# A change to a kernel

A Trainium2 kernel in raw Bass. Each change is traced through the code before it is run; then its result is given, and at the end why.

## The inputs

From the reference program:

~~~python
kernel_name = 'mk_seq_postln_d1_jaxref_r8_20e676'
_drawn_inputs = setup_inputs
def setup_inputs(seed: int=0):
    np.random.seed(seed)
    _w = jnp.asarray
    def _L0_attn_setup():
        import jax, jax.numpy as jnp
        import numpy as np
        N_HEAD = 32
        ROPE_BASE = 10000.0
        def _rope_cos_sin(T, n_elem, dtype):
            theta = 1.0 / ROPE_BASE ** (jnp.arange(0, n_elem, 2, dtype=dtype) / n_elem)
            seq_idx = jnp.arange(T, dtype=dtype)
            idx_theta = jnp.outer(seq_idx, theta)
            idx_theta2 = jnp.concatenate([idx_theta, idx_theta], axis=-1)
            return (jnp.cos(idx_theta2), jnp.sin(idx_theta2))
        def _apply_rope(x, cos, sin):
            d2 = x.shape[-1] // 2
            rot = jnp.concatenate([-x[..., d2:], x[..., :d2]], axis=-1)
            return x * cos + rot * sin
        key = jax.random.key(seed)
        k1, k2, k3, k4 = jax.random.split(key, 4)
        B, T, C = (1, 256, 512)
        s_in = 1.0 / np.sqrt(C)
        return {'x': jax.random.normal(k1, (B, T, C), jnp.float32), 'w_attn': jax.random.normal(k2, (3 * C, C), jnp.float32) * s_in, 'w_proj': jax.random.normal(k3, (C, C), jnp.float32) * s_in, 'adapter_wte': jax.random.normal(k4, (10, C), jnp.float32), 'gating': jnp.ones((1,), jnp.float32)}
    _L0_attn_in = _L0_attn_setup()
    def _L0_ffn_setup():
        import jax, jax.numpy as jnp
        import numpy as np
        TOP_K = 2
        SCALING = 32.0 / 64.0
        key = jax.random.key(seed)
        ks = jax.random.split(key, 6)
        Bsz, S, Din, Dout, R, E = (4, 256, 512, 512, 64, 16)
        x = jax.random.normal(ks[0], (Bsz, S, Din), dtype=jnp.float32)
        base_w = jax.random.normal(ks[1], (Dout, Din), dtype=jnp.float32) * 0.02
        base_b = jax.random.normal(ks[2], (Dout,), dtype=jnp.float32) * 0.02
        A = jax.random.normal(ks[3], (R, Din), dtype=jnp.float32) * (1.0 / np.sqrt(Din))
        B = jax.random.normal(ks[4], (E, Dout, R), dtype=jnp.float32) * 0.02
        router_w = jax.random.normal(ks[5], (E, Din), dtype=jnp.float32) * 0.02
        return {'x': x, 'base_w': base_w, 'base_b': base_b, 'A': A, 'B': B, 'router_w': router_w}
    _L0_ffn_in = _L0_ffn_setup()
    _d = {'L0_attn_x': _L0_attn_in['x'], 'L0_attn_w_attn': _L0_attn_in['w_attn'], 'L0_attn_w_proj': _L0_attn_in['w_proj'], 'L0_attn_adapter_wte': _L0_attn_in['adapter_wte'], 'L0_attn_gating': _L0_attn_in['gating'], 'L0_ffn_base_w': _L0_ffn_in['base_w'], 'L0_ffn_base_b': _L0_ffn_in['base_b'], 'L0_ffn_A': _L0_ffn_in['A'], 'L0_ffn_B': _L0_ffn_in['B'], 'L0_ffn_router_w': _L0_ffn_in['router_w']}
    _x0 = _d['L0_attn_x']
    _d['L0_attn_x'] = jax.random.normal(jax.random.fold_in(jax.random.key(seed), 1), (2, 1024, 512), dtype=_x0.dtype)
    del _x0
    return _d
def setup_inputs(seed=0):
    import zlib
    import numpy as np
    out = dict(_drawn_inputs(seed))
    spreads = {}
    factors = {'L0_ffn_base_b': 3.179}
    for name, (base, spread) in spreads.items():
        noise = np.random.default_rng([zlib.crc32(name.encode()), seed]).standard_normal(out[name].shape)
        drawn = base * np.exp(spread * noise) if base else spread * noise
        out[name] = jnp.asarray(drawn.astype(out[name].dtype))
    for name, factor in factors.items():
        out[name] = (out[name] * factor).astype(out[name].dtype)
    return out
~~~

## The kernel

This version passes the check below. Parts that the changes do not touch are left out, as marked.

~~~python
from contextlib import ExitStack
import concourse.bass as bass
from concourse import mybir
F32 = mybir.dt.float32
F32R = mybir.dt.float32r
I32 = mybir.dt.int32
ALU = mybir.AluOpType
ACT = mybir.ActivationFunctionType
AX = mybir.AxisListType
NB, T, C, H = 2, 1024, 512, 32
HD = C // H
J = 10
E, R = 16, 64
P = 128
CC = C // P
TT = 512
NTT = T // TT
BANK = 512
HG = 4
GB = H // HG
G = NB * GB
QT = T // P
PARTS = 2
TERMS = [(0, 0), (1, 0), (0, 1)]
KR = len(TERMS) * HD
KX = KR + 2
HALF = P // 2
NEG = -3.0e38
VW = 32
# ... lines 30 to 34 left out
MAX_BANKS = [
    [(0, 0, 1), (2, 0, 3)],
    [(1, 0, 2), (5, 4, 2)],
    [(3, 0, 4)],
    [(4, 0, 4)],
    [(4, 4, 1), (6, 4, 3)],
    [(5, 0, 4)],
    [(6, 0, 4)],
    [(7, 0, 4)],
# ... lines 44 to 49 stand in the diff
CHUNKS = G // 2
STEPS = [(0, 0), (0, 3), (0, 1), (0, 2)] + [(1, kb) for kb in (0, 7, 1, 6, 2, 5, 3, 4)]
NS = len(STEPS)
LAST_STEP = [max(n for n in range(NS) if STEPS[n][0] == hf) for hf in range(2)]
SCORE_BANKS = HG * NS
SCORE_BUFS, MAX_BUFS, PT_BUFS = 3, 4, 6
DIAGONAL = [n for n in range(NS) if STEPS[n][1] // 4 == STEPS[n][0]]
def queries(st):
    hf, kb = STEPS[st]
    return max(hf * BANK, kb * P), (hf + 1) * BANK
def width(st):
# ... lines 61 to 70 stand in the diff
assert COPY_AT[0] + SCORE_BUFS <= VALUES_AT[LAST_STEP[0] + 1]
assert COPY_AT[1] - SCORE_BANKS + SCORE_BUFS <= VALUES_AT[0] and COPY_AT[0] < SCORE_BANKS <= COPY_AT[1]
LAST_VALUES_AT = [15, 21, 27, 31, 36, 39, 41, 42, 45, 48, 49, 50]
LAST_COPY_AT = [32, 58]
def values_at(g):
    return LAST_VALUES_AT if g == G - 1 else VALUES_AT
def copy_at(g):
    return LAST_COPY_AT if g == G - 1 else COPY_AT
SLOTS = NMX + 1
def place_slots():
    first, calc_at, rows_at, slot, tiles = [], None, None, 0, 0
    for c in range(SCORE_BANKS):
        first.append(slot)
        for _ in range(PAIRS_AT.count(c)):
            if tiles == NMX - LEAD:
                calc_at = slot
            if tiles == NMX - LEAD + ROWS_LAG:
                rows_at = slot
                slot += 1
            slot, tiles = slot + 2, tiles + 2
    assert slot == SLOTS and tiles == NMX
    return first + [SLOTS], calc_at, rows_at
FIRST, CALC_AT, ROWS_AT = place_slots()
def max_tile(slot):
    n = LEAD + slot - (ROWS_AT < slot)
    return 1 + n // NMX, n % NMX
def held(g, slot):
    return g + (1 if slot == ROWS_AT else max_tile(slot)[0]) < G
PRO = NMX + 1 + LEAD
USE0 = [PRO]
for _g in range(G):
    USE0.append(USE0[-1] + sum(held(_g, n) for n in range(SLOTS)))
# ... lines 103 to 108 stand in the diff
LATE_ROTATE = (22, 26)
LATE_BANKS = [6, 7, 0, 1]
KEEP_CHUNKS = [3, 5, 8, 11]
KEEP_PAIRS = [23, 28]
LEAD_FIRST = 3
LEAD_CHUNKS = [2]
# ... lines 115 to 132 left out
LOADS = 2 * (len(runs(0)) + len(runs(1)))
SOFT_ORDER = [(0, 0), (1, 0), (0, 1), (2, 0), (1, 1), (3, 0), (2, 1), (3, 1)]
SOFT_STEPS = (1, 4)
SOFT_TILE = 4 * sum(SOFT_STEPS)
def soft_before(a_, part_):
    return sum(SOFT_STEPS[p_] for _, p_ in SOFT_ORDER[:SOFT_ORDER.index((a_, part_))])
def first_slots(c):
    return min(FIRST[c], max(0, 2 * ((c - LEAD_CHUNKS[-1] - 2) // 2)))
# ... lines 141 to 148 left out
def build(nc, d):
    with ExitStack() as ctx:
        def sem(name):
            return ctx.enter_context(nc.semaphore(name))
        def psum(name, cols, dt=F32):
            return ctx.enter_context(nc.psum_tensor(name, [P, cols], dt))
        def sb(stack, name, shape, dt=F32):
            return stack.enter_context(nc.sbuf_tensor(name, shape, dt))
        q_parts = nc.dram_tensor("q_parts", (NB * H, PARTS, HD, T), F32, kind="Internal").ap()
        dens = nc.dram_tensor("dens", (2, HG, T), F32, kind="Internal").ap()
        k_parts = nc.dram_tensor("k_parts", (NB * H, PARTS, HD, T), F32, kind="Internal").ap()
        ident = sb(ctx, "ident", [P, P])
        ones = sb(ctx, "ones", [4 * QT, P], F32R)
        cmask = sb(ctx, "cmask", [P, BANK])
        mx = [sb(ctx, f"mx{i}", [P, 2, HG, QT]) for i in range(3)]
        mall = sb(ctx, "mall", [P, HG * QT])
        mneg = sb(ctx, "mneg", [P, 2, 2, 2 * QT], F32R)
        mrow = [sb(ctx, f"mrow{i}", [2 * HG * QT, P], F32R) for i in range(3)]
        v_all = sb(ctx, "v_all", [P, G, QT, HG * HD])
        y_all = sb(ctx, "y_all", [P, CC, NB * T])
        with ExitStack() as a:
            cs = sb(a, "cs", [P, 2, T])
# ... lines 171 to 196 left out
        bc = ctx.enter_context(ExitStack())
        wph = sb(bc, "wph", [P, CC, C], F32R)
        wpl = sb(bc, "wpl", [P, CC, C], F32R)
        arh = sb(bc, "arh", [P, CC, R + E], F32R)
        rev = sb(bc, "rev", [P, E])
        hr = [sb(bc, f"hr{i}", [P, R]) for i in range(2)]
        ex = [sb(bc, f"ex{i}", [P, E]) for i in range(2)]
        sm = sb(bc, "sm", [P, 72])
        rt = sb(bc, "rt", [P, 6, E])
        comb = [sb(bc, f"comb{i}", [P, E]) for i in range(2)]
        arl = sb(bc, "arl", [P, CC, R + E], F32R)
        sb(bc, "spare", [P, 688 - 2 * R - 4 * E - 72 - 6 * E - CC * (R + E)])
        qs, ks = [None] * 3, [None] * 3
        for i in range(3):
            qs[i] = sb(bc, f"qs{i}", [P, 2, T], F32R)
            ks[i] = sb(bc, f"ks{i}", [P, 2, T], F32R)
        vb = [sb(bc, f"vb{i}", [P, QT, HG, VW]) for i in range(2)]
        yts = sb(bc, "yts", [P, T])
        yv = sb(bc, "yv", [P, T])
# ... lines 216 to 221 stand in the diff
            return (flat if flat.dtype == dt else flat.bitcast(dt))[:, i * C:(i + 1) * C]
        yth, ytl = ([rows_of(qs[2], 2 * n + i).rearrange("p (c n) -> p c n", c=CC) for i in range(2)] for n in range(2))
        gth, gtl = (ks[2][:, i].rearrange("p (c n) -> p c n", c=8) for i in range(2))
        gth_end, gtl_end = (qs[2][:, i].rearrange("p (c n) -> p c n", c=8) for i in range(2))
        xth_first, xtl_first = (part_[:, 0:CC] for part_ in (gth, gtl))
# ... lines 227 to 238 left out
        x1, xb = ([v_all[:].rearrange("p g q n -> p (g q n)")[:, (2 * n + i) * C:(2 * n + i + 1) * C] for i in range(2)] for n in range(2))
        wfh, wfl, wbh1 = (buf[:].rearrange("p r t -> p (r t)").rearrange("p (c n) -> p c n", c=CC)
                          for buf in (qs[1], ks[1], ks[0]))
        with ExitStack() as b:
            pt = [sb(b, f"pt{i}", [P, HG, BANK]) for i in range(PT_BUFS)]
# ... lines 244 to 251 left out
            outb = [sb(c, f"outb{i}", [P, C]) for i in range(2)]
        bank = [psum(f"bank{i}", 2 * 512) for i in range(4)]
        def half(i, dt=None):
            return bank[i // 2][:, 512 * (i % 2):512 * (i % 2) + 512]
        def max_out(use):
            if EARLY[1] <= use <= NMX:
# ... lines 258 to 263 stand in the diff
            return not isinstance(value, int) or value > 0
        def apart(eng, value):
            if not isinstance(value, int):
                eng.sem_inc(S("carrier"), 1)
        def S(name):
            if name not in s:
                s[name] = sem(name)
            return s[name]
# ... lines 272 to 281 left out
        v_flat = v_all[:].rearrange("p g q n -> p (g q n)")
# ... lines 283 to 292 left out
        def slot_of(g):
            return 2 * g % 3
        def issue_group(eng, g, slot, done):
            for dst, src, pick in ((qs[slot], q_parts, 0), (ks[slot], k_parts, 1)):
                heads = src[g * HG:(g + 1) * HG].rearrange("(r a) s d t -> a s d r t", a=2)
                for r, n, p0 in runs(pick):
                    for par in range(2):
                        r0 = HALF * par + HD * r
                        eng.dma_start(dst[r0:r0 + HD * n].bitcast(F32),
                                      heads[par, p0:p0 + n].rearrange("s d r t -> (s d) r t")).then_inc(S(done), 16)
        @block.sync
        def _(sp):
# ... lines 305 to 321 left out
            sp.dma_start(cmask[:, BANK - P:], d["cmask"]).then_inc(S("mask_ld"), 16)
            def load_x(b, u, tau, hf):
                sp.wait_ge(S("x_high"), HEAD["x_high"] + 2 * tau + hf)
                sp.wait_ge(S("x_low"), HEAD["x_low"] + 2 * tau + hf)
                sp.dma_start(xs[:], xT_d[:, 2 * hf:2 * hf + 2, b * T + u * TT:b * T + (u + 1) * TT]).then_inc(S("x_ld"), 16)
# ... lines 327 to 334 left out
            def load_group(g):
                if g >= 3:
                    sp.wait_ge(S("score_full"), SCORE_BANKS * (g - 2))
                issue_group(sp, g, slot_of(g), f"qk{g % 3}")
            def load_ones(slots, done):
                sp.wait_ge(S("ones_set"), 1)
                for i in slots:
                    for par in range(2):
                        r0 = HALF * par
# ... lines 344 to 350 stand in the diff
                                 mrow[g % 3][4 * QT * par:4 * QT * (par + 1)].bitcast(F32)).then_inc(S(f"mrow{g % 3}"), 16)
            for b in range(NB):
                for u in range(NTT):
                    tau = NTT * b + u
                    more = tau + 1 < TILES
                    if more:
                        load_x(*divmod(tau + 1, NTT), tau + 1, 0)
                    store_unit(b, u, tau, 0)
                    if tau + 2 < TILES:
                        load_x(*divmod(tau + 1, NTT), tau + 1, 1)
                    store_unit(b, u, tau, 1)
                    if tau + 2 == TILES:
                        load_x(*divmod(tau + 1, NTT), tau + 1, 1)
# ... lines 364 to 371 left out
                    if tau == TILES - 2:
                        sp.wait_ge(S("unit_full"), HEAD["unit_full"] + NU * (tau + 1))
                        load_group(0)
                        load_ones([slot_of(0)], "ones0_ld")
# ... lines 376 to 378 left out
            load_ones([slot_of(1), slot_of(2)], "ones_ld")
# ... lines 380 to 384 left out
            def move_y(g, i):
                r0, q0, a0 = HALF * (g % 2), i * BANK, VW // 2 * i
# ... lines 387 to 389 left out
                for h in range(HG):
                    sp.dma_start(den[VW * h + a0:VW * h + a0 + VW // 2],
                                 yts[VW * h + HD:VW * h + HD + 1, q0:q0 + BANK].rearrange("o (a b) -> o a b", b=T // 32)
# ... lines 393 to 395 left out
                for h in range(HG):
                    sp.dma_start(yv[r0 + HD * h:r0 + HD * h + HD, q0:q0 + BANK], yts[VW * h:VW * h + HD, q0:q0 + BANK]
                                 ).then_inc(S(f"y{i}_moved"), 16)
            def spread_den(g):
                r0 = HALF * (g % 2)
                sp.wait_ge(S("den_inverted"), g + 1)
                if g >= 2:
                    sp.wait_ge(S("den_spread"), 16 * HG * (g - 1))
                sp.dma_start(dens[g % 2].rearrange("h (a b) -> (h a) b", b=T // 32), rden[:]).then_inc(S("den_stored"), 16)
                sp.wait_ge(S("den_stored"), 16 * (g + 1))
                for h in range(HG):
                    sp.dma_start(rspread[r0 + HD * h:r0 + HD * h + HD], dens[g % 2, h].partition_broadcast(HD)
                                 ).then_inc(S("den_spread"), 16)
            def sp_group(g):
                if g + 2 < G:
# ... lines 411 to 422 stand in the diff
                        load_weight(n)
                    sp.wait_ge(S("pv_done"), (G - 1) * NS)
                    load_xin(0, 0)
                    load_xin(1, 1)
                if g > 0:
                    move_y(g - 1, 1)
                    spread_den(g - 1)
                if g + 1 < G:
                    store_max(g + 1, use_of(g, ROWS_AT))
# ... lines 432 to 456 left out
        def _(gp):
# ... lines 458 to 463 left out
            def divide(k, i):
                g, n = 2 * k + 1, 2 * k + i
                q0 = i * BANK
                gp.wait_ge(S("den_spread"), 16 * HG * (g + 1))
                gp.wait_ge(S("y_added"), HEAD["y_added"] + n)
                gp.tensor_tensor(yv[:, q0:q0 + BANK], yv[:, q0:q0 + BANK], rspread[:, q0:q0 + BANK], ALU.mult
                                 ).then_inc(S("y_divided"), 1)
                gp.wait_ge(S("y_divided"), n + 1)
                t0 = (k // CC) * T + q0
                ydst = y_all[:, k % CC, t0:t0 + BANK]
                gp.tensor_tensor(ydst, ydst, yv[:, q0:q0 + BANK], ALU.add).then_inc(S("y_added"), 1)
            def build_v(g):
# ... lines 476 to 478 left out
                gp.tensor_copy(vb[g % 2][:, :, :, 0:HD], v_all[:, g].rearrange("p q (h e) -> p q h e", e=HD)
                               ).then_inc(S("v_built"), 1)
# ... lines 481 to 489 left out
            def split_y(t, m):
                if isinstance(t, int) and t == 0:
                    gp.wait_ge(S("y_added"), HEAD["y_added"] + 2 * CC)
                    gp.wait_ge(S("score_full"), (G - 2) * SCORE_BANKS)
                if ahead(t - 1):
                    gp.wait_ge(S("proj_full"), t - 1)
                    apart(gp, t)
                src = y_all[:, :, bass.ds(t * P, P)]
                gp.tensor_copy(yth[m], src).then_inc(S("y_high"), 1)
# ... lines 499 to 504 stand in the diff
                gp.wait_ge(S("wp_high"), c_ + 1)
                gp.tensor_tensor(wpl[:, c_], wst[0][:, c_], wph[:, c_], ALU.subtract).then_inc(S("wp_low"), 1)
            def gp_group(g):
                if g == G - 2:
                    split_y(0, 0)
                    split_y(1, 1)
# ... lines 511 to 516 stand in the diff
                        gp.affine_select(out=blk, in_=blk, compare_op=ALU.is_ge, fill=0.0, base=0,
                                         pattern=[[0, HG], [1, P]], channel_multiplier=-1).then_inc(S("diag_masked"), 1)
                    if st == LAST_STEP[0] and g + 1 < G:
                        build_v(g + 1)
                    if g >= 2 and g % 2 == 0 and st in DIVIDE_STEPS:
                        divide(g // 2 - 1, DIVIDE_STEPS.index(st))
                    if g == G - 1 and st in SPLIT_Y_STEPS:
                        split_y(2 + SPLIT_Y_STEPS.index(st), SPLIT_Y_STEPS.index(st))
# ... lines 525 to 527 left out
            def add_bias(t, m):
# ... lines 529 to 533 left out
                gp.tensor_tensor(xb[m], x1[m], bias[:], ALU.add).then_inc(S("x1_biased"), 1)
            def expand(t, m):
# ... lines 536 to 539 left out
                gp.tensor_tensor(gbuf[m][:], comb[m][:].unsqueeze(2).to_broadcast([P, E, R]),
                                 hr[m][:].unsqueeze(1).to_broadcast([P, E, R]), ALU.mult).then_inc(S("g_built"), 1)
# ... lines 542 to 553 left out
        def _(act):
# ... lines 555 to 560 left out
            def x_high(tau, m, hf):
                act.wait_ge(S("x_ld"), 16 * (2 * tau + hf))
                act.wait_ge(S("unit_full"), HEAD["unit_full"] + NU * (tau - 1))
                if tau == TILES - 1:
                    act.wait_ge(S("max_full"), EARLY[0])
# ... lines 566 to 574 left out
            def evac(tau, w, out, src):
                act.wait_ge(S("value_full"), NV * tau + w + 1)
                act.copy(out, src).then_inc(S("value_read"), 1)
# ... lines 578 to 589 left out
            for b in range(NB):
                for u in range(NTT):
                    tau = NTT * b + u
                    def v_out(a_):
                        return v_all[:, bass.ds(b * GB, GB), u * 4 + a_, :]
                    def y_out(a_):
                        return y_all[:, :, b * T + u * TT + a_ * P:b * T + u * TT + (a_ + 1) * P]
# ... lines 597 to 643 left out
            def evac_y(g, i):
                act.wait_ge(S("pv_done"), NS * g + LAST_STEP[i] + 1)
                if g > 0:
                    act.wait_ge(S(f"y{i}_moved"), 16 * 2 * HG * g)
                act.copy(yts[:, i * BANK:(i + 1) * BANK], values_out).then_inc(S("y_copied"), 1)
# ... lines 649 to 655 left out
                for c0, nc_ in g_halves(t):
                    act.copy(expanded(t)[0][:, c0:c0 + nc_].rearrange("p c n -> p (c n)"),
                             bank[0][:, c0 * P:(c0 + nc_) * P]).then_inc(S("g_high"), 1)
            def router_exp(t, m):
                act.wait_ge(S("router_neg_max"), t + 1)
# ... lines 661 to 670 stand in the diff
                        evac_y(g - 1, 1)
                    if c == HG and g == 0:
                        for i in range(2):
                            act.wait_ge(S(f"pst{i}"), HEAD[f"pst{i}"] + 16 * 4 * TILES * 2)
                    if g == G - 1 and c == HIGH_X_AT:
                        hi_x(0, 0)
# ... lines 677 to 681 left out
                    act.activation(pt[k % PT_BUFS][:, h, 0:width(st)], half(n % SCORE_BUFS)[:, 0:width(st)],
                                   ACT.Exp, scale=float(HD) ** -0.5).then_inc(S("exp_done"), 1)
            def high_b():
                act.wait_ge(S("cw3_ld"), 16)
                act.wait_ge(S("score_full"), G * SCORE_BANKS)
# ... lines 687 to 707 left out
        def _(ve):
            ve.memset(cmask[:, 0:BANK - P], 0.0).then_inc(S("mask_cleared"), 1)
# ... lines 710 to 737 left out
            for m in range(3):
                ve.memset(mx[m][:], NEG).then_inc(S("max_cleared"), 1)
            def spread_adapter():
# ... lines 741 to 743 left out
                ve.tensor_tensor(avbd[:].rearrange("p a (h e) -> p a h e", e=HD),
                                 half(7)[0:80].rearrange("p (a h e) -> p a h e", a=4, e=HD),
                                 avm[:].unsqueeze(1).unsqueeze(3).to_broadcast([80, 4, 8, HD]), ALU.mult
                                 ).then_inc(S("adapter_v_spread"), 1)
                ve.wait_ge(S("adapter_k_transposed"), 1)
                for hg in range(2):
                    for hf in range(2):
                        i = 2 * hg + hf
                        ve.tensor_tensor(akbd[:, hg, hf],
                                         akm[:].unsqueeze(2).to_broadcast([P, 16, J]),
                                         half(6)[:, 80 * i:80 * i + J].unsqueeze(1).to_broadcast([P, 16, J]),
                                         ALU.mult).then_inc(S("adapter_k_spread"), 1)
            def rotate(tau, u, j):
# ... lines 757 to 767 left out
                ve.tensor_tensor(ro[:, 0], a_, cos, ALU.mult).then_inc(S("unit_read"), 1)
                ve.tensor_tensor(rtmp[0][:], b_, sin, ALU.mult).then_inc(S("unit_read"), 1)
                ve.tensor_tensor(ro[:, 1], b_, cos, ALU.mult).then_inc(S("unit_read"), 1)
                ve.tensor_tensor(rtmp[1][:], a_, sin, ALU.mult).then_inc(S("unit_read"), 1)
                ve.wait_ge(S("unit_read"), HEAD["unit_read"] + 4 * (n + 1))
                ve.tensor_tensor(ro[:, 0], ro[:, 0], rtmp[0][:], ALU.subtract)
                ve.tensor_tensor(ro[:, 1], ro[:, 1], rtmp[1][:], ALU.add).then_inc(S("roped"), 1)
# ... lines 775 to 783 left out
            def soft_scale(tau, a_):
                m, n = 4 * tau + a_, SOFT_TILE * tau + soft_before(a_, 1)
                ve.wait_ge(S("adapter_exp"), m + 1)
                ve.tensor_reduce(asum[:, 1], asb[a_ % 2][:], AX.X, ALU.add).then_inc(S("adapter_step"), 1)
# ... lines 788 to 790 left out
                ve.tensor_scalar(asum[:, 3], asum[:, 2], gate[:, 0:1], None, ALU.mult).then_inc(S("adapter_step"), 1)
                ve.wait_ge(S("adapter_step"), n + 3)
                ve.tensor_tensor(pa[a_][:], asb[a_ % 2][:], asum[:, 3].unsqueeze(2).to_broadcast([P, H, J]),
                                 ALU.mult).then_inc(S("adapter_step"), 1)
            def max_bank(g, w, use):
                pr, par, pieces = max_of(w)
# ... lines 797 to 802 stand in the diff
                    if k0 + nk == qt + 1:
                        last = ve.tensor_tensor_reduce(blk, blk, cmask[:, BANK - nk * P:], 1.0, NEG, ALU.add, ALU.max,
                                                       mx[m][:, 0, h, qt:qt + 1])
                    else:
                        last = ve.tensor_reduce(mx[m][:, 1, h, qt:qt + 1], blk, AX.X, ALU.max)
# ... lines 808 to 814 stand in the diff
                rows = mall[:].rearrange("p (a n) -> p a n", a=2)
                ve.tensor_scalar(mneg[:, :, 0], rows, -1.0, None, ALU.mult).then_inc(S("max_neg_high"), 1)
                ve.wait_ge(S("max_neg_high"), g + 1)
                ve.scalar_tensor_tensor(out=mneg[:, :, 1], in0=rows, scalar=-1.0, in1=mneg[:, :, 0],
                                        op0=ALU.mult, op1=ALU.subtract).then_inc(S("max_negated"), 1)
            def copy_rows(g, use):
                ve.wait_ge(S("max_full"), use + 1)
                ve.tensor_copy(mrow[g % 3][:], max_out(use)[0:2 * HG * QT, 0:P]
                               ).then_inc(S("max_read"), 1)
# ... lines 824 to 859 left out
            def invert(g):
                for i in range(2):
                    ve.wait_ge(S(f"y{i}_moved"), 16 * 2 * HG * (g + 1))
                if g > 0:
                    ve.wait_ge(S("den_stored"), 16 * g)
                ve.reciprocal(rden[:], den[:]).then_inc(S("den_inverted"), 1)
            def ve_group(g):
                for slot in range(SLOTS if g < G - 1 else 0):
                    if slot == CALC_AT and g + 1 < G:
# ... lines 869 to 875 stand in the diff
                    else:
                        n, w = max_tile(slot)
                        max_bank(g + n, w, use_of(g, slot))
            for w in range(LEAD):
                max_bank(1, w, NMX + 1 + w)
            ve.wait_ge(S("value_full"), NV * TILES)
# ... lines 882 to 903 left out
            def lo_g(t):
                for i, (c0, nc_) in enumerate(g_halves(t)):
# ... lines 906 to 908 left out
            def add_residual(t, m):
                ve.wait_ge(S("proj_full"), t + 1)
                ve.wait_ge(S(f"xin{m}"), 16 * ((t >> 1) + 1) if not isinstance(t, int) else 16 * (t // 2 + 1))
                ve.tensor_tensor(xin[m], xin[m], half(PROJ_BANK), ALU.add).then_inc(S("attn_summed"), 1)
            def add_ff(t, m):
                ve.wait_ge(S("ff_full"), t + 1)
                ve.wait_ge(S("x1_biased"), t + 1)
                ve.tensor_tensor(xb[m], xb[m], half(FF_BANK[m]), ALU.add).then_inc(S("ff_summed"), 1)
            def norms(j, m):
# ... lines 918 to 935 left out
                for c_, src, _, _ in work:
                    last = ve.bn_stats(sm[:, 16 + 6 * c_:22 + 6 * c_], src)
                link(last, alone=True)
                for c_, _, _, _ in work:
# ... lines 940 to 942 left out
                link(ve.tensor_scalar(v, var, EPS, None, ALU.add))
                link(ve.tensor_scalar(y.bitcast(I32), v.bitcast(I32), -0.5, float(0x5F3759DF), ALU.mult, ALU.add))
                if not sure and j == NTC + 2:
                    link(ve.tensor_scalar(sm[:, 38:39], v, -0.5, None, ALU.mult))
                    for _ in range(NEWTON):
                        link(ve.scalar_tensor_tensor(out=u, in0=y, scalar=sm[:, 38:39], in1=y, op0=ALU.mult, op1=ALU.mult))
                        link(ve.scalar_tensor_tensor(out=y, in0=u, scalar=1.5, in1=y, op0=ALU.add, op1=ALU.mult))
                for _ in range(NEWTON if sure or j < NTC + 2 else 0):
                    link(ve.tensor_tensor(u, y, y, ALU.mult))
                    link(ve.scalar_tensor_tensor(out=u, in0=u, scalar=-0.5, in1=v, op0=ALU.mult, op1=ALU.mult))
                    link(ve.scalar_tensor_tensor(out=y, in0=u, scalar=1.5, in1=y, op0=ALU.add, op1=ALU.mult))
                for c_, src, out, done in work:
# ... lines 955 to 959 left out
                    elif sure or j >= 5:
                        ve.wait_ge(S(f"ost{1 - m}"), 16 * ((j - 3) >> 1))
                    ve.tensor_scalar(out, src, sm[:, 28 + 2 * c_:29 + 2 * c_], sm[:, 34 + c_:35 + c_],
                                     ALU.subtract, ALU.mult).then_inc(S(done), 1)
            def route(t, m):
# ... lines 965 to 977 left out
                ve.tensor_scalar(sm[:, 8 + o:9 + o], top[:, 0:1], -1.0, None, ALU.mult).then_inc(S("router_neg_max"), 1)
# ... lines 979 to 984 left out
                link(ve.scalar_tensor_tensor(out=rt[:, 0], in0=e_, scalar=big[:, 0:1], in1=rev[:],
                                             op0=ALU.is_equal, op1=ALU.mult))
# ... lines 987 to 991 left out
                link(ve.scalar_tensor_tensor(out=rt[:, 2], in0=rt[:, 1], scalar=-2.0, in1=e_, op0=ALU.mult, op1=ALU.add))
                sync()
                link(ve.scalar_tensor_tensor(out=rt[:, 3], in0=rt[:, 2], scalar=big[:, 1:2], in1=rev[:],
                                             op0=ALU.is_equal, op1=ALU.mult))
# ... lines 996 to 998 left out
                link(ve.scalar_tensor_tensor(out=rt[:, 4], in0=rt[:, 3], scalar=sm[:, 65:66], in1=rt[:, 1],
                                             op0=ALU.is_equal, op1=ALU.add))
                sync()
                link(ve.tensor_tensor(rt[:, 5], rt[:, 4], e_, ALU.mult))
                link(ve.tensor_tensor(sm[:, 66:67], big[:, 0:1], big[:, 1:2], ALU.add))
                sync()
                link(ve.scalar_tensor_tensor(out=sm[:, 67:68], in0=sm[:, 9 + o:10 + o], scalar=1e-6, in1=sm[:, 66:67],
                                             op0=ALU.mult, op1=ALU.add))
# ... lines 1007 to 1011 left out
                ve.tensor_scalar(comb[m][:], rt[:, 5], sm[:, 68:69], 0.5, ALU.mult, ALU.mult).then_inc(S("combine"), 1)
                if isinstance(t, int):
                    assert step[0] == 13 * (t + 1)
            ve.wait_ge(S("score_full"), (G - 1) * SCORE_BANKS)
# ... lines 1016 to 1055 left out
        def _(pe):
            pe.nop().then_inc(S("unit_full"), HEAD["unit_full"])
            pe.wait_ge(S("mask_cleared"), 1)
            for _ in range(WARM_UP):
                pe.matmul(half(7)[:, 0:BANK - P], cmask[:, 0:P], cmask[:, 0:BANK - P], start=True, stop=True)
            def adapter():
                pe.wait_ge(S("adapter_low"), 1)
                for i, (piece, bk) in enumerate(((W_K, 6), (W_V, 7))):
# ... lines 1064 to 1114 left out
            def a_scores(tau, a_):
# ... lines 1116 to 1120 left out
                if tau + 2 >= TILES and a_ < 2:
                    pe.wait_ge(S("max_read"), EARLY[tau + 2 - TILES])
# ... lines 1123 to 1127 left out
            def a_trans(tau, a_, w):
                out = v_use(tau, w)
                pe.wait_ge(S("adapter_step"), SOFT_TILE * tau + soft_before(a_, 1) + SOFT_STEPS[1])
                src = pa[a_][:].rearrange("p h j -> p (h j)")
                for i in range(4):
                    last = pe.transpose(out[0:80, i * P:(i + 1) * P], src[:, 80 * i:80 * i + 80], ident[:])
# ... lines 1134 to 1140 left out
            def free_bank(use):
                if use < EARLY[1]:
                    if use >= 2:
                        pe.wait_ge(S("max_read"), use - 1)
                elif use < NMX + 1:
                    n = use - EARLY[1]
                    if n >= MAX_BUFS:
                        pe.wait_ge(S("max_read"), use - MAX_BUFS + 1)
                    elif LATE_BANKS[n] < 2:
# ... lines 1150 to 1157 stand in the diff
                (_, kb), (q0, q1) = STEPS[st], queries(st)
                if c == 0:
                    pe.wait_ge(S(f"mrow{g % 3}"), 32 * (g // 3 + 1))
                if g == 0 and c == 0:
                    pe.wait_ge(S("ones0_ld"), 16 * 2)
                if g == 1 and c == 0:
                    pe.wait_ge(S("ones_ld"), 16 * 4)
                n = g * SCORE_BANKS + c
                if n >= SCORE_BUFS:
                    pe.wait_ge(S("exp_done"), n + 1 - SCORE_BUFS)
                r0 = HALF * (h % 2)
                pe.matmul(half(n % SCORE_BUFS)[:, 0:q1 - q0], ks[slot_of(g)][r0:r0 + KX, h // 2, kb * P:(kb + 1) * P],
                          qs[slot_of(g)][r0:r0 + KX, h // 2, q0:q1], start=True, stop=True).then_inc(S("score_full"), 1)
            def max_scores(g, w, use, slot):
# ... lines 1172 to 1177 stand in the diff
                    col += nk * P
                last.then_inc(S("max_full"), 1)
            def group_max(g, w, use):
                if w == 0:
                    pe.wait_ge(S(f"qk{g % 3}"), 16 * LOADS * (g // 3 + 1))
                max_scores(g, w, use, slot_of(g))
            def keep_on(out, n=BANK):
                pe.matmul(out[:, 0:n], ident[:], cmask[:, 0:n], start=True, stop=True)
            def trans_rows(g, use):
                out = free_bank(use)
# ... lines 1188 to 1190 left out
                pe.transpose(out[0:2 * HG * QT, 0:P], mneg[:].rearrange("p a s n -> p (a s n)").bitcast(F32),
                             ident[:]).then_inc(S("max_full"), 1)
            early = [0]
            def early_max():
                w = early[0]
                if w == 0:
                    pe.wait_ge(S("qk_early"), 16 * LOADS)
                if w == EARLY[0]:
                    pe.wait_ge(S("qk0"), 16 * LOADS)
                for n in range(2):
                    if w in (0, *EARLY):
                        before = 4 * (TILES - 2 + (0, *EARLY).index(w)) - 1 + n
                        pe.wait_ge(S("adapter_shifted"), HEAD["adapter_shifted"] + before)
                    max_scores(0, w + n, w + n, 1 if w < EARLY[0] else slot_of(0))
# ... lines 1205 to 1264 left out
            def weighted(g, st):
                (hf, kb), (q0, q1) = STEPS[st], queries(st)
                if st == 0:
                    pe.wait_ge(S("v_built"), g + 1)
                if st == 0 and g > 0:
                    pe.wait_ge(S("y_copied"), 2 * g)
                if st == LAST_STEP[0] + 1:
                    pe.wait_ge(S("y_copied"), 2 * g + 1)
                if st in DIAGONAL:
                    pe.wait_ge(S("diag_masked"), 8 * g + DIAGONAL.index(st) + 1)
                else:
                    pe.wait_ge(S("exp_done"), g * SCORE_BANKS + HG * (st + 1))
                src = pt[(NS * g + st) % PT_BUFS]
                for h in range(HG):
                    last = pe.matmul(values_out[VW * h:VW * h + VW, q0 - hf * BANK:], vb[g % 2][:, kb, h, :],
                                     src[:, h, 0:q1 - q0], start=(kb == 0), stop=(st == LAST_STEP[hf]))
                last.then_inc(S("pv_done"), 1)
            def pe_group(g):
                slots = FIRST if g else [first_slots(c) for c in range(SCORE_BANKS)] + [SLOTS]
                for c in range(SCORE_BANKS):
                    if g == 0 and c in LEAD_CHUNKS:
                        for w in range(2):
                            w += 2 * (LEAD_FIRST + LEAD_CHUNKS.index(c))
                            group_max(1, w, NMX + 1 + w)
                    for slot in range(slots[c], slots[c + 1]):
                        if not held(g, slot) or g == G - 1:
                            continue
                        if slot == ROWS_AT:
                            trans_rows(g + 1, use_of(g, slot))
                        else:
                            n, w = max_tile(slot)
                            if g == 0 and c in KEEP_PAIRS and slot == slots[c]:
                                keep_on(free_bank(use_of(g, slot)), 2 * P)
                            group_max(g + n, w, use_of(g, slot))
# ... lines 1299 to 1303 left out
                    if g > 0 and c + SCORE_BANKS in values_at(g - 1):
                        weighted(g - 1, values_at(g - 1).index(c + SCORE_BANKS))
                    if c in values_at(g):
                        weighted(g, values_at(g).index(c))
            pe.wait_ge(S("unit_read"), HEAD["unit_read"] + 4 * NU * TILES)
            pe.wait_ge(S("value_read"), HEAD["value_read"] + NV * TILES)
            for w in range(2 * LEAD_FIRST):
                if w == MAX_BUFS:
                    keep_on(half(SCORE_BUFS - 1))
                group_max(1, w, NMX + 1 + w)
            keep_on(half(SCORE_BUFS - 1))
            def proj(t, m, parts=range(CC)):
                if 0 in parts:
                    pe.wait_ge(S("y_low"), t + 1)
# ... lines 1318 to 1324 stand in the diff
                for c_ in parts:
                    last = three(pe, half(PROJ_BANK), yth[m][:, c_], ytl[m][:, c_], wph[:, c_], wpl[:, c_], c_ == 0, c_ == CC - 1)
                if CC - 1 in parts:
                    last.then_inc(S("proj_full"), 1)
            def t_x(t, m):
                pe.wait_ge(S("x1_built"), t + 1)
# ... lines 1331 to 1335 left out
            def ar(t, m, parts=range(CC)):
# ... lines 1337 to 1343 left out
                if isinstance(t, int) and t == 1:
                    pe.wait_ge(S("exp_done"), G * SCORE_BANKS)
# ... lines 1346 to 1352 left out
            def first_tiles(c):
                if c == X_AT:
                    t_x(0, 0)
                if c in ROUTER_AT:
                    half_ = ROUTER_AT.index(c)
                    ar(0, 0, range(2 * half_, 2 * half_ + 2))
                for t in range(2):
                    if c in PROJ_AT[t]:
                        proj(t, t, [PROJ_AT[t].index(c)])
            for g in range(G):
                pe_group(g)
            for st in range(NS):
                if st == NS - 1:
                    t_x(1, 1)
                if values_at(G - 1)[st] >= SCORE_BANKS:
                    weighted(G - 1, st)
            proj(2, 0)
            def t_g(t, m):
# ... lines 1371 to 1373 left out
                else:
                    pe.wait_ge(S("exp_done"), G * SCORE_BANKS)
# ... lines 1376 to 1379 left out
            def base(t, m):
                if ahead(t - 1):
                    pe.wait_ge(S("ff_summed"), t - 1)
                elif isinstance(t, int) and t == 0:
# ... lines 1384 to 1400 left out
            def pe_c(j, m):
# ... lines 1402 to 1414 left out
                if sure or 1 <= j <= NTC:
                    base(j - 1, 1 - m)
# ... lines 1417 to 1419 left out
def constants():
    import numpy as np
    theta = np.float32(1.0) / np.power(np.float32(10000.0), (np.arange(0, HD, 2, dtype=np.float32) / np.float32(HD)))
    angle = np.outer(np.arange(T, dtype=np.float32), theta.astype(np.float32)).astype(np.float32)
# ... lines 1424 to 1426 left out
    return {
# ... lines 1428 to 1431 left out
        "cmask": np.where(p[None, :] <= p[:, None], 0.0, NEG).astype(np.float32),
        "rev": np.ascontiguousarray(np.broadcast_to(np.arange(E, 0, -1, dtype=np.float32), (P, E))),
    }
def kernel(L0_attn_x, L0_attn_w_attn, L0_attn_w_proj, L0_attn_adapter_wte, L0_attn_gating, L0_ffn_base_w,
# ... lines 1436 to 1439 left out
    x = np.asarray(L0_attn_x).reshape(NB * T, C)
    w = np.asarray(L0_attn_w_attn)
    qk = w[:2 * C].reshape(2, 2, 16, 2, 8, C).transpose(0, 1, 3, 2, 4, 5).reshape(2 * C, C)
    arrays = {
        "x": x,
        "xT": x.T,
        "w_attnT": np.concatenate([qk, w[2 * C:]]).T,
        "w_projT": np.asarray(L0_attn_w_proj).T,
        "adapterT": np.asarray(L0_attn_adapter_wte).T,
        "gating": np.asarray(L0_attn_gating),
        "base_wT": np.asarray(L0_ffn_base_w).T,
        "base_b": np.asarray(L0_ffn_base_b),
        "arT": np.concatenate([np.asarray(L0_ffn_A), np.asarray(L0_ffn_router_w)]).T,
# ... lines 1453 to 1457 left out
    d = {k: nc.dram_tensor("in_" + k, v.shape, mybir.dt.from_np(v.dtype), kind="ExternalInput").ap() for k, v in arrays.items()}
    d["out"] = nc.dram_tensor("out", (NB * T, C), F32, kind="ExternalOutput").ap()
    build(nc, d)
    r = run_bass_kernel_spmd(nc, [{"in_" + k: v for k, v in arrays.items()}], core_ids=[0])
    return r.results[0]["out"].reshape(NB, T, C)
~~~

## The check

Each version is built for the chip and then run in the instruction-level simulator with its race detector on. The run must end, and the outputs must be finite and agree with the reference within bounds. A version can fail by a data race, a semaphore race, a deadlock, NaN or inf, wrong values, a read of memory that it has not written, or a refusal by the build. The simulator fills memory that was never written with NaN and refuses most reads of bytes that still belong to an earlier tile.

## Change 1, to the kernel above

~~~diff
--- before.py
+++ after.py
@@ -44,6 +44,12 @@
     [(7, 4, 4)],
 ]
 NMB = len(MAX_BANKS)
+JOINED, EXCESS = 7, 8
+BANK_ORDER = [[0, 1, 2, 3, EXCESS, 4, 5, 6, JOINED], [EXCESS, 0, 1, 2, 3, 4, 5, 6, JOINED]]
+EXCESS_FROM = 4
+EXCESS_LAG = 1
+EXCESS_AT = [2, 5, 17, 27]
+NEGATE_STEP = 8
 NMX = HG * NMB
 LEAD = 8
 ROWS_LAG = 2
@@ -61,10 +67,17 @@
     return queries(st)[1] - queries(st)[0]
 def max_of(w):
     pr, r = divmod(w, 2 * NMB)
-    return pr, r % 2, MAX_BANKS[r // 2]
-VALUES_AT = [13, 17, 19, 22, 26, 33, 37, 42, 44, 48, 51, 57]
-COPY_AT = [23, 58]
-PAIRS_AT = [0, 2, 6, 7, 11, 13, 16, 18, 22, 23, 26, 28, 31, 33, 37, 41, 42, 46]
+    return pr, r % 2, MAX_BANKS[BANK_ORDER[pr][r // 2]]
+def bank_of(w):
+    pr, r = divmod(w, 2 * NMB)
+    return BANK_ORDER[pr][r // 2]
+def excess(g, w):
+    return g >= EXCESS_FROM and bank_of(w) == EXCESS
+def joined(g, w):
+    return g >= EXCESS_FROM and bank_of(w) == JOINED
+VALUES_AT = [13, 17, 19, 22, 27, 30, 34, 37, 42, 45, 50, 52]
+COPY_AT = [23, 55]
+PAIRS_AT = [0, 2, 3, 4, 8, 10, 13, 15, 17, 22, 23, 26, 32, 34, 37, 41, 44, 46]
 INVERT_AT = 26
 DIVIDE_STEPS = [9, 11]
 assert all(a < b for a, b in zip(VALUES_AT, VALUES_AT[1:])) and VALUES_AT[-1] - SCORE_BANKS < VALUES_AT[0]
@@ -103,6 +116,21 @@
 MAX_TOTAL = USE0[G]
 def use_of(g, slot):
     return USE0[g] + sum(held(g, n) for n in range(slot))
+def slots_with(kind, g):
+    return [n for n in range(SLOTS) if n != ROWS_AT and held(g, n) and kind(g + max_tile(n)[0], max_tile(n)[1])]
+EXCESS_USES = [use_of(_g, n) for _g in range(G) for n in slots_with(excess, _g)]
+EXCESS_CHUNK = {n: EXCESS_LAG + max(c for c in range(SCORE_BANKS) if FIRST[c] <= n) for n in slots_with(excess, EXCESS_FROM)}
+assert len(EXCESS_CHUNK) == HG and all(max_tile(n)[0] == 1 for n in EXCESS_CHUNK)
+def reads_before(use):
+    return use - sum(u < use for u in EXCESS_USES)
+def excess_before(g):
+    return sum(len(slots_with(excess, n)) for n in range(min(g, G)))
+def joins_read(g):
+    return reads_before(use_of(g, slots_with(joined, g)[-1])) + 1
+def head_of(w):
+    pr, par, _ = max_of(w)
+    return 2 * par + pr
+EXCESS_HEADS = [head_of(max_tile(n)[1]) for n in slots_with(excess, EXCESS_FROM)]
 NTC = NB * QT
 EARLY = (14, 20)
 EARLY_AT = [[(1, 1), (1, 3), (2, 1), (2, 2), (3, 0), (3, 1), (3, 3)], [(1, 1), (1, 2), (1, 3)]]
@@ -216,6 +244,7 @@
         rspread = sb(bc, "rspread", [P, T])
         den = sb(bc, "den", [P, T // 32])
         rden = sb(bc, "rden", [P, T // 32])
+        nq = sb(bc, "nq", [P, 2, P], F32R)
         def rows_of(buf, i, dt=F32R):
             dims = "p a t" if len(buf.shape) == 3 else "p a b c"
             flat = buf[:].rearrange(f"{dims} -> p ({dims[2:]})")
@@ -258,6 +287,8 @@
                 return half(LATE_BANKS[(use - EARLY[1]) % MAX_BUFS])
             return half(6 + use % 2) if use < EARLY[1] else half(SCORE_BUFS + use % MAX_BUFS)
         values_out = half(SCORE_BUFS + MAX_BUFS)
+        def excess_buf(g, h):
+            return v_all[:, g + 1 - HG + h].rearrange("p q n -> p (q n)")
         block = ctx.enter_context(nc.Block())
         s = {}
         def ahead(value):
@@ -344,7 +375,7 @@
                         sp.dma_start(ks[i][r0 + KR:r0 + KX].rearrange("s r (q t) -> s (r q) t", t=P).bitcast(F32),
                                      ones[:].bitcast(F32)).then_inc(S(done), 16)
             def store_max(g, use):
-                sp.wait_ge(S("max_read"), use + 1)
+                sp.wait_ge(S("max_read"), reads_before(use) + 1)
                 for par in range(2):
                     r0 = HALF * par
                     sp.dma_start(qs[slot_of(g)][r0 + KR:r0 + KX].rearrange("s r (q t) -> s (r q) t", t=P).bitcast(F32),
@@ -411,12 +442,14 @@
                     load_group(g + 2)
                 if g == SPLIT_GROUP - 1:
                     sp.wait_ge(S("v_built"), GB)
+                    sp.wait_ge(S("max_read"), joins_read(6))
                     load_weight(0)
                 if g == G - 2:
+                    sp.wait_ge(S("max_read"), joins_read(10))
                     load_weight(1)
                     sp.dma_start(rev[:], d["rev"]).then_inc(S("rev_ld"), 16)
                 if g == G - 1:
-                    sp.wait_ge(S("max_read"), MAX_TOTAL)
+                    sp.wait_ge(S("max_read"), reads_before(MAX_TOTAL))
                     sp.dma_start(ar_raw, d["arT"].rearrange("(c p) n -> p c n", p=P)).then_inc(S("ar_ld"), 16)
                     sp.wait_ge(S("v_built"), G)
                     for n in (2, 3):
@@ -499,6 +532,20 @@
                 gp.wait_ge(S("y_high"), t + 1)
                 apart(gp, t)
                 gp.tensor_tensor(ytl[m], src, yth[m], ALU.subtract).then_inc(S("y_low"), 1)
+            def negate_q(g):
+                gp.wait_ge(S(f"qk{(g + 1) % 3}"), 16 * LOADS * ((g + 1) // 3 + 1))
+                gp.wait_ge(S("excess_copied"), excess_before(g))
+                gp.wait_ge(S("diag_masked"), 8 * (g - 1) + sum(n < NEGATE_STEP for n in DIAGONAL))
+                for par in range(2):
+                    r0 = HALF * par
+                    gp.tensor_scalar(nq[r0:r0 + KR], qs[slot_of(g + 1)][r0:r0 + KR, :, T - P:].bitcast(F32), -1.0, None, ALU.mult
+                                     ).then_inc(S("q_negated"), 1)
+                    gp.wait_ge(S("q_negated"), 2 * (g + 1 - EXCESS_FROM) + par + 1)
+            def mask_excess(g, i):
+                blk = excess_buf(g, EXCESS_HEADS[i])[:, BANK - P:]
+                gp.wait_ge(S("excess_copied"), excess_before(g) + i + 1)
+                gp.affine_select(out=blk, in_=blk, compare_op=ALU.is_ge, fill=0.0, base=0,
+                                 pattern=[[-1, P]], channel_multiplier=1).then_inc(S("excess_masked"), 1)
             def split_proj(c_):
                 gp.wait_ge(S("cw0_ld"), 16)
                 gp.tensor_copy(wph[:, c_], wst[0][:, c_]).then_inc(S("wp_high"), 1)
@@ -511,6 +558,11 @@
                 for st in range(NS):
                     if g == SPLIT_GROUP and 1 <= st <= CC:
                         split_proj(st - 1)
+                    for i in range(len(slots_with(excess, g))):
+                        if EXCESS_AT[i] // HG == st:
+                            mask_excess(g, i)
+                    if st == NEGATE_STEP and g + 1 < G and slots_with(excess, g + 1):
+                        negate_q(g + 1)
                     if st in DIAGONAL:
                         gp.wait_ge(S("exp_done"), g * SCORE_BANKS + HG * (st + 1))
                         blk = pt[(NS * g + st) % PT_BUFS][:, :, 0:P]
@@ -661,10 +713,21 @@
                 act.copy(hr[m][:], router_bank(t)[:, 0:R]).then_inc(S("hidden"), 1)
                 act.activation(ex[m][:], router_bank(t)[:, R:R + E], ACT.Exp, bias=sm[:, 8 + 2 * m:9 + 2 * m], scale=1.0,
                                accum_out=sm[:, 9 + 2 * m:10 + 2 * m]).then_inc(S("router_exp"), 1)
+            def copy_excess(g, i):
+                use = use_of(g, slots_with(excess, g)[i])
+                if i == 0:
+                    act.wait_ge(S("v_built"), g + 1)
+                    if slots_with(joined, g - 1):
+                        act.wait_ge(S("max_read"), joins_read(g - 1))
+                act.wait_ge(S("max_full"), use + 1)
+                act.activation(excess_buf(g, EXCESS_HEADS[i]), max_out(use), ACT.Relu).then_inc(S("excess_copied"), 1)
             def act_group(g):
                 for c in range(SCORE_BANKS):
                     st, h = divmod(c, HG)
                     n, k = g * SCORE_BANKS + c, NS * g + st
+                    for i, slot in enumerate(slots_with(excess, g)):
+                        if EXCESS_CHUNK[slot] == c:
+                            copy_excess(g, i)
                     if c == copy_at(g)[0]:
                         evac_y(g, 0)
                     if c == COPY_AT[1] - SCORE_BANKS and g > 0:
@@ -797,6 +860,12 @@
                 h = 2 * par + pr
                 ve.wait_ge(S("max_full"), use + 1)
                 src, m = max_out(use), g % 3
+                if joined(g, w):
+                    i = EXCESS_HEADS.index(h)
+                    ve.wait_ge(S("excess_masked"), excess_before(g - 1) + i + 1)
+                    ve.tensor_tensor_reduce(src, src, excess_buf(g - 1, h), 1.0, NEG, ALU.add, ALU.max,
+                                            mx[m][:, 1, h, QT - 1:QT]).then_inc(S("max_read"), 1)
+                    return
                 col, last = 0, None
                 for qt, k0, nk in pieces:
                     blk = src[:, col:col + nk * P]
@@ -808,7 +877,9 @@
                     col += nk * P
                 last.then_inc(S("max_read"), 1)
             def max_rows(g, use):
-                ve.wait_ge(S("max_read"), use)
+                if EXCESS_FROM <= g:
+                    ve.wait_ge(S("slot_cleared"), min(g + 1 - EXCESS_FROM, 3))
+                ve.wait_ge(S("max_read"), reads_before(use))
                 ve.tensor_reduce(mall[:], mx[g % 3][:].rearrange("p s h q -> p (h q) s"), AX.X, ALU.max
                                  ).then_inc(S("max_joined"), 1)
                 ve.wait_ge(S("max_joined"), g + 1)
@@ -869,7 +940,10 @@
                         max_rows(g + 1, use_of(g, slot))
                     if slot == FIRST[INVERT_AT] and g > 0:
                         invert(g - 1)
-                    if not held(g, slot):
+                    if slot == SLOTS - 1 and EXCESS_FROM - 3 <= g < EXCESS_FROM:
+                        ve.wait_ge(S("max_joined"), g + 1)
+                        ve.memset(mx[g % 3][:, 0, :, QT - 1], NEG).then_inc(S("slot_cleared"), 1)
+                    if not held(g, slot) or slot in slots_with(excess, g):
                         continue
                     if slot == ROWS_AT:
                         copy_rows(g + 1, use_of(g, slot))
@@ -1150,8 +1224,10 @@
                         pe.wait_ge(S("unit_read"), HEAD["unit_read"] + 4 * (NU * TILES - 1))
                 elif use <= NMX + MAX_BUFS:
                     pe.wait_ge(S("max_read"), NMX - 1 if (use % MAX_BUFS) != 3 else NMX + 1)
+                elif use - MAX_BUFS in EXCESS_USES:
+                    pe.wait_ge(S("excess_copied"), EXCESS_USES.index(use - MAX_BUFS) + 1)
                 else:
-                    pe.wait_ge(S("max_read"), use - MAX_BUFS + 1)
+                    pe.wait_ge(S("max_read"), reads_before(use - MAX_BUFS) + 1)
                 return max_out(use)
             def score(g, c):
                 st, h = divmod(c, HG)
@@ -1172,6 +1248,12 @@
                 pr, par, pieces = max_of(w)
                 r0 = HALF * par
                 out, col = free_bank(use), 0
+                if excess(g, w):
+                    pe.wait_ge(S("q_negated"), 2 * (g + 1 - EXCESS_FROM))
+                    pe.matmul(out, qs[slot][r0:r0 + KR, pr, T - P:], ks[slot][r0:r0 + KR, pr, BANK:], start=True, stop=False)
+                    pe.matmul(out, nq[r0:r0 + KR, pr], ks[slot][r0:r0 + KR, pr, 0:BANK], start=False, stop=True
+                              ).then_inc(S("max_full"), 1)
+                    return
                 for qt, k0, nk in pieces:
                     last = pe.matmul(out[:, col:col + nk * P], qs[slot][r0:r0 + KR, pr, qt * P:(qt + 1) * P],
                                      ks[slot][r0:r0 + KR, pr, k0 * P:(k0 + nk) * P], start=True, stop=True)
@@ -1318,7 +1400,7 @@
                     if ahead(t):
                         pe.wait_ge(S("attn_summed"), t)
                     if isinstance(t, int) and t == 0:
-                        pe.wait_ge(S("max_read"), MAX_TOTAL)
+                        pe.wait_ge(S("max_read"), reads_before(MAX_TOTAL))
                     if isinstance(t, int) and t == 2:
                         pe.wait_ge(S("router_exp"), 1)
                     pe.wait_ge(S("wp_low"), CC)
~~~

### Trace

1. The diff, hunk by hunk.
 - Constants: names JOINED=7 and EXCESS=8 and adds BANK_ORDER, EXCESS_AT and others.
 - `max_of` is permuted. VALUES_AT, COPY_AT and PAIRS_AT are retimed.
 - Helpers: `slots_with`, EXCESS_USES, EXCESS_CHUNK, `reads_before`, `joins_read`, EXCESS_HEADS.
 - SBUF gains `nq`. `excess_buf` aliases `v_all`.
 - SP: `max_read` thresholds change, and weight loads gain waits.
 - GpSimd: `negate_q` (qs to nq) and `mask_excess`.
 - ACT: `copy_excess` (PSUM to `v_all`).
 - VectorE: joined reduction, `slot_cleared` memset, skipped excess slots.
 - PE: `free_bank` waits, a two-matmul excess bank, and the `proj` threshold.

2. Arithmetic. G=16, NMX=36. Bank 7 is query tile 7 with key blocks 0..3; bank 8 is the same queries with blocks 4..7. Excess tiles are w=8, 9, 18, 19 (heads 0, 2, 1, 3); joined tiles are w=16, 17, 34, 35 (same heads). The new bank holds b−a, Relu gives max(b−a,0), and adding a gives max(a,b). Is the causal mask kept? `pattern=[[-1, P]], channel_multiplier=1` keeps p−j≥0 in the last 128 columns, key block 7, and fills 0, which leaves a. The value is right, and `EXCESS_HEADS.index(h)` matches the copy order.

3. Slots. PAIRS_AT has 18 entries, so 36 tiles. CALC_AT=28 and ROWS_AT=30. Slot 0 is w=8, since LEAD=8 has w=0..7 prefetched. Excess slots are 0, 1, 10, 11; joined slots are 8, 9, 26, 27. FIRST[0]=0, FIRST[1]=2, FIRST[10]=10, FIRST[11]=12, so EXCESS_CHUNK gives 1, 1, 11, 11. The assertion of four entries, all in the next group, holds. COPY_AT: 23+3=26≤27; 55−48+3=10≤13; 52−48=4<13. All assertions hold.

4. Counts. `reads_before(use)` subtracts earlier excess uses. VectorE skips exactly those slots and increments `max_read` for every other use in order. `free_bank` for slots 4, 5 waits for `excess_copied` of slots 0, 1; for slots 14, 15 it waits for slots 10, 11. Past use `NMX + MAX_BUFS`, every other wait is `reads_before(use - MAX_BUFS) + 1`. Each bank therefore waits for its actual reader, and `max_full` still counts once per use because only the second excess matmul increments. An unprinted wait on MAX_TOTAL cannot be examined; the two printed ones are converted.

5. `nq`. Is it written before the PE reads it? `gp_group(2)` at step 8 calls `negate_q(3)`, which waits `qk1` for two loads (groups 1 and 4) and raises `q_negated` to 1, then 2. Tile group 4 waits for 2*(4+1−4)=2. Last: tile group 15 waits 24, reached in `gp_group(13)`. Rows 0..47 and 64..111 are written, exactly the rows read. Overwrite: `excess_copied >= excess_before(g)` covers all four copies of the preceding set, each after its matmul's `max_full`. The later reload of the q slot waits for scores issued after the excess matmul, which itself waited for `q_negated`. That closes it.

6. `excess_buf(g,h)` is `v_all[:, g-3+h]`, 8*64=512 columns. For g=3 it is indices 0..3, for g=8 5..8, for g=14 11..14. Could it overwrite values not yet built? `v_built >= g+1` says 0..g are built, and GpSimd reads g+1 at step 3, outside the range. Reuse by the next group is shifted by one; `joins_read(g-1)` waits for slot 27's read, and by then all four heads have been read. The late copies (i=2, 3) follow on the same ACT queue.

7. Weights. The placement of `wst` is left out. Guards `joins_read(6)` and `joins_read(10)` release indices up to 3 and up to 7, which fits four-group weight regions 0..3 and 4..7. Weights 2, 3 follow the wait for `reads_before(MAX_TOTAL)`. SPLIT_GROUP is not printed either. `invert(g-1)` at FIRST[26]=22 needs SP's `move_y(g-1,1)`, so the wait would be circular only if SP met `joins_read(6)` in group 6 or earlier. No printed line shows that.

8. `mx[g%3][:, 0, :, 7]`. Groups 4 and up no longer write it, so stale maxima would remain. The memset at slot 36 of `ve_group` 1, 2, 3 covers buffers 1, 2, 0 after `max_joined >= g+1`; groups 4, 5, 6 first need them in `max_rows`, which waits `slot_cleared` 1, 2, 3. Ordered.

9. Deadlock, middle group. PE puts slots 0, 1 at chunk 0; ACT copies before exp 1; PE slots 4, 5 at chunk 3 wait for that copy. GpSimd masks at steps 0, 1, 4, 6. Joined slot 9 needs mask 1, which follows the diagonal mask of step 0 (exps 0..3); PE meets its bank at chunk 13. Slots 10, 11 go out at chunk 10 and are copied at 11. Slot 27 needs mask 3, after exp 23; its bank is wanted again from chunk 34 on. `weighted` step 3 at chunk 22 needs exps 12..15, step 5 at 30 needs exps to 23, step 11 at chunk 4 of the next group needs exp 47. `negate_q` sits after exp 31 of the preceding group. No cycle appears.

10. Legality. The joined VectorE instruction has one PSUM input and one SBUF input, with fp32 output to PSUM: the Trainium skill's PSUM page allows one PSUM tensor input and 4-byte writes. GpSimd touches only SBUF. ACT's Relu is, by the skill's ScalarE page, in every table set, so it is there beside Exp. The excess pair uses `start=True` then `start=False` in a bank of its own, 512 fp32 columns.

11. Space. Persistent: 5,760+65,536=71,296 bytes. `bc`: weights and small tensors 20,480, qs/ks 49,152, vb 8,192, yts/yv 8,192, rspread/den/rden 4,352, nq 1,024, total 91,392. `pt`: 49,152. Sum 211,840 against about 208 KiB: about 1,000 left on the printed tensors. Lines 244 to 251 may add more, but that is not shown.

12. `nq` also moves `pt` up by 1,024 bytes. Does `pt[0]` then reach a phase-a staging buffer still being stored? In `act_group` ACT waits for `pst` only at `c == HG`, so chunks 0..3 write `pt[0]` before it. The layout of stack `a` is left out, so this stays a possible risk and not a finding.

13. Group 0 and the tail. `first_slots` stays monotone and ends at SLOTS; a KEEP_PAIRS chunk adds at most a warming matmul, in a bank that `free_bank` has released. Early tiles of group 0 use only a reordered list of complete banks. For g=14 the excess serves group 15; for g=15 nothing is held.

14. Weighing. Every printed new count and alias closes. The riskiest access is ACT's write of `excess_buf` into `v_all`, closed by `act.wait_ge(S("v_built"), g + 1)` and `joins_read(g - 1)`. Residual risks are the hidden layout of stack `a`, `wst`, and the tight SBUF total. The forecast is a pass.

Verdict before the run: it passes the check (chance of passing: 77 in 100).

### Result

The version passed the check. It also gave the right result on a Trainium2 chip.

## Why change 1 passed

A near version failed with a data race:

~~~text
RaceCondition: Serialization hazard (Pool instruction with Q7 core 4 reading SBUF partitions 64-79 then Pool instruction with Q7 core 0 reading SBUF partitions 64-79): the earlier instruction is Pool instruction #50 and engine Pool is only synchronized with Pool instructions through #49 when the current instruction issues; two Q7 cores both reading, or both writing, the same 16 SBUF partitions at the same time can corrupt data and hang the Pool engine (seen on trn2 hardware). Make the Pool engine wait for the earlier instruction's completion before it issues the current one.
Earlier instruction:
[cut]
~~~

From that version to this one:

~~~diff
--- before.py
+++ after.py
@@ -536,8 +536,10 @@
                 gp.wait_ge(S(f"qk{(g + 1) % 3}"), 16 * LOADS * ((g + 1) // 3 + 1))
                 gp.wait_ge(S("excess_copied"), excess_before(g))
+                gp.wait_ge(S("diag_masked"), 8 * (g - 1) + sum(n < NEGATE_STEP for n in DIAGONAL))
                 for par in range(2):
                     r0 = HALF * par
                     gp.tensor_scalar(nq[r0:r0 + KR], qs[slot_of(g + 1)][r0:r0 + KR, :, T - P:].bitcast(F32), -1.0, None, ALU.mult
                                      ).then_inc(S("q_negated"), 1)
+                    gp.wait_ge(S("q_negated"), 2 * (g + 1 - EXCESS_FROM) + par + 1)
             def mask_excess(g, i):
                 blk = excess_buf(g, EXCESS_HEADS[i])[:, BANK - P:]
~~~

The fragile place is `negate_q`, which issues Pool instructions starting at different partitions. For `par` = 1, `r0` is 64, so Q7 core 0 handles partitions 64 to 79. In an instruction starting at partition 0, such as the diagonal `gp.affine_select` on `pt`, core 4 handles them.

The message gives the rule: two Q7 cores both reading, or both writing, the same 16 partitions can corrupt data, so Pool must wait for the earlier completion. Data dependence plays no part. The near version lacked both added waits, and its message matches the entry side: core 4 reads, then core 0. The `par` = 1 copy is likely the later one. The message does not name #50, but a start-0 instruction such as a diagonal mask fits.

`gp.wait_ge(S("diag_masked"), 8 * (g - 1) + sum(n < NEGATE_STEP for n in DIAGONAL))` closes entry. `DIAGONAL` is 0, 1, 2, 3, 5, 7, 9, 11, so six masks precede step 8. The first call, `negate_q(3)` in group 2, waits for 22, reached by step 7's mask. That mask follows the group's `mask_excess` calls, and each core works in order.

`gp.wait_ge(S("q_negated"), ...)` after each copy closes the exit, where a start-0 instruction follows. With the first wait alone: not run.

The trace in hindsight. The forecast was right. Step 5 took `nq` and decided data order, but ended "That closes it" without looking at which Q7 cores touch partitions 64 to 79. It noted that `q_negated` rises to 1 and then 2, but not why Pool waits on it, and it never treated the `diag_masked` wait. The real risk was thus missed.

Step 9 is false in "its bank is wanted again from chunk 34 on": slot 27 is first issued at chunk 34, and slot 31, four uses later, takes its bank at chunk 41. The conclusion of no cycle stands.

Steps 7 and 12 rested on left-out placements and `SPLIT_GROUP`; step 11's total omitted unseen lines. The pass settles their doubts about space, `pt` and the weight waits for this version.

To carry over. When a change adds a Pool instruction whose operands start at another partition than its neighbours', map Q7 cores from each start and require a completion wait on entry and on exit wherever two cores share 16 partitions.
